# A change to a kernel

A Trainium2 kernel in raw Bass. Each change is traced through the code before it is run; then its result is given, and at the end why.

## The inputs

The reference program's inputs, by name, type and shape:

~~~text
x: float32 [6250, 256]
src: int32 [100000]
dst: int32 [100000]
L0_gnn_Wq: float32 [256, 256]
L0_gnn_bq: float32 [256]
L0_gnn_Wk: float32 [256, 256]
L0_gnn_bk: float32 [256]
L0_gnn_Wv: float32 [256, 256]
L0_gnn_bv: float32 [256]
L0_gnn_Wo: float32 [256, 256]
L0_gnn_bo: float32 [256]
L0_gnn_W1: float32 [256, 512]
L0_gnn_b1: float32 [512]
L0_gnn_W2: float32 [512, 256]
L0_gnn_b2: float32 [256]
L0_gnn_bn1_g: float32 [256]
L0_gnn_bn1_b: float32 [256]
L0_gnn_bn2_g: float32 [256]
L0_gnn_bn2_b: float32 [256]
L1_gnn_w1: float32 [256, 512]
L1_gnn_b1: float32 [512]
L1_gnn_eps1: float32 []
L1_gnn_w2: float32 [512, 512]
L1_gnn_b2: float32 [512]
L1_gnn_eps2: float32 []
L1_gnn_w3: float32 [512, 256]
L1_gnn_b3: float32 [256]
L1_gnn_eps3: float32 []
~~~

## The kernel

This version passes the check below. Parts that the changes do not touch are left out, as marked.

~~~python
import concourse.bass as bass
from concourse import mybir
from contextlib import ExitStack
import itertools
from collections import namedtuple
F32 = mybir.dt.float32
F32R = mybir.dt.float32r
BF16 = mybir.dt.bfloat16
I32 = mybir.dt.int32
ALU = mybir.AluOpType
ACT = mybir.ActivationFunctionType
AX = mybir.AxisListType
N = 6250
E = 100000
D = 256
HEADS = 8
DH = D // HEADS
# ... lines 18 to 20 left out
NB = 125
BLOCKS = N // NB
PAIRS = BLOCKS // 2
# ... lines 24 to 26 left out
T = 17
RE = T * P
TW = D + HEADS
EPP = 800
EP = E // EPP
# ... lines 32 to 48 left out
CUTS = CHUNKS_G
# ... lines 50 to 71 left out
        self.engine, self.sem, self.n = engine, sem, 0
# ... lines 73 to 86 left out
def build(nc, x, src, dst, Wq, bq, Wk, bk, Wv, bv, Wo, bo, W1, b1, W2, b2, g1, be1, g2, be2,
          w1, c1, eps1, w2, c2, eps2, w3, c3, eps3, out):
    edges = nc.dram_tensor("edge_records", (E + RE, REC), I32).ap()
    table0 = nc.dram_tensor("table0", (N, TW), F32).ap()
# ... lines 91 to 98 left out
    with ExitStack() as ctx:
        def sb(name, shape, dt=F32):
            return ctx.enter_context(nc.sbuf_tensor(name, shape, dt))
        banks = [ctx.enter_context(nc.psum_tensor(f"bank{n}", [P, 512], F32)) for n in range(8)]
# ... lines 103 to 135 left out
        bqkv_sb = early_sb("bqkv_sb", [NB, 3 * D])
# ... lines 137 to 140 left out
        def phase_semaphores(phase, clear_later=False):
# ... lines 142 to 147 left out
            def sem(name):
                in_use.append(nc.alloc_semaphore(name))
                return in_use[-1]
            phase.callback(clear)
            return sem
        def first_store(engine, stored):
            n = next(spare_rows)
            engine.dma_start(spare[n:n + 1, :], identity[0:1, :]).then_inc(stored, 16)
        def block_rows(table, b):
            return table[bass.ds(b * NB, NB), :]
# ... lines 158 to 164 left out
        with ExitStack() as phase:
# ... lines 166 to 196 left out
            found = early_tile("found", [EP, CUTS, EPP], I32)
# ... lines 198 to 204 left out
            which = early_tile("which", [EP, 1], I32)
# ... lines 206 to 226 left out
            def _(sp):
# ... lines 228 to 236 left out
                for n, b in enumerate((bq, bk, bv)):
                    sp.dma_start(bqkv_sb[:, n * D:(n + 1) * D], b.partition_broadcast(NB)).then_inc(loaded, 16)
                n_loads = 6
                sp.wait_ge(pair_made, 1)
                sp.dma_start(pairs[0:E // ROW, :].rearrange("(p r) c -> p (r c)", p=EP),
                             pair_all.rearrange("p e c -> p (e c)")).then_inc(pair_stored, 16)
                sp.dma_start(pairs[E // ROW:E // ROW + ROWS, :], pair_tail).then_inc(pair_stored, 16)
# ... lines 244 to 256 left out
            def _(pool):
# ... lines 258 to 285 left out
                for c in range(CUTS):
                    pool.indirect_dma_start(
                        out=found[:, c, :], out_offset=None, in_=dst.rearrange("(p e) -> p e", e=EPP),
# ... lines 289 to 291 left out
            def _(dve):
# ... lines 293 to 303 left out
                order.step(dve.tensor_scalar(which[:, :], node[:, 0:1], -float(GB // 2), 1.0 / GB, ALU.add, ALU.mult))
# ... lines 305 to 310 left out
                order.step(dve.tensor_scalar(cut_row[:, :], cut_row[:, :], float(EP - 1), None, ALU.min))
# ... lines 312 to 314 left out
                order.step(dve.tensor_scalar(whole, own, -float(GD // 2), 1.0 / GD, ALU.add, ALU.mult))
# ... lines 316 to 318 left out
                order.step(dve.tensor_scalar(whole, src_f[:, :], -float(NB // 2), 1.0 / NB, ALU.add, ALU.mult))
                order.step(dve.tensor_copy(high_f[:, :], whole))
                order.step(dve.scalar_tensor_tensor(pair_all[:, :, 0], high_f[:, :], -float(NB), src_f[:, :], ALU.mult, ALU.add))
                order.step(dve.scalar_tensor_tensor(compared, high_f[:, :], float(GD), own, ALU.mult, ALU.add))
                order.step(dve.scalar_tensor_tensor(pair_all[:, :, 1], group_f[:, :], float(CODES - GD), compared, ALU.mult, ALU.add))
# ... lines 324 to 329 left out
                for c in range(CUTS):
                    dve.wait_ge(rows_found[c], 16)
                    order.step(dve.tensor_scalar(below[:, :], found[:, c, :], cut_at[:, c:c + 1], 0.0, ALU.is_lt, ALU.add,
                                                 accum_out=cut_count[:, c:c + 1]))
                order.step(dve.scalar_tensor_tensor(cut_count[:, :], cut_row[:, :], float(EPP), cut_count[:, :], ALU.mult, ALU.add))
                dve.sem_inc(begins_ready, 1)
                begin = cut_count[:, :]
                order.step(dve.tensor_scalar(first_row[:, :], begin, -float(ROW - 1) / 2, 1.0 / ROW, ALU.add, ALU.mult))
                order.step(dve.tensor_copy(first_row_f[:, :], first_row[:, :]))
                order.step(dve.memset(next_first[:, :], float(E)))
                order.step(dve.memset(first_f[:, :], float(E)))
# ... lines 341 to 347 left out
                order.step(dve.scalar_tensor_tensor(over[:, :], first_row_f[:, :], -float(ROW), end_copy[:, :], ALU.mult, ALU.add))
                order.step(dve.tensor_scalar(over[:, :], over[:, :], float(CAP), None, ALU.is_gt))
# ... lines 350 to 358 left out
                for e in range(2):
                    order.step(dve.scalar_tensor_tensor(ends_f[:, e, :], first_f[:, e:e + BLOCKS], -float(E), over_row[:, :], ALU.add, ALU.mult))
                    order.step(dve.tensor_scalar(dense_ends[:, e, :], ends_f[:, e, :], float(E), None, ALU.add))
# ... lines 362 to 382 left out
        with ExitStack() as phase:
# ... lines 384 to 393 left out
            def tile(name, shape, dt=F32):
                return phase.enter_context(nc.sbuf_tensor(f"d_{name}", shape, dt))
# ... lines 396 to 452 left out
            def _(sp):
                sp.dma_start(edges[0:E, :].rearrange("(p e) c -> p (e c)", e=EPP),
                             record_all.bitcast(I32).rearrange("p e c -> p (e c)")).then_inc(records_stored, 16)
                sp.dma_start(edges[E:E + RE, :].rearrange("(p e) c -> p (e c)", e=T),
# ... lines 457 to 496 left out
            def _(act):
                def copy_lists(c):
                    act.wait_ge(lists_turned, c + 1)
                    act.activation(lists[:, c, :, :].rearrange("p k g -> p (k g)"), banks[7][:, 0:2 * CHUNK], ACT.Copy).then_inc(lists_copied, 1)
                copy_lists(0)
                for d in range(DENSE):
                    if d >= 2:
                        act.wait_ge(stage_stored[d % 2], 16 * (d // 2))
                    for h, (g0, g1) in enumerate(HALVES):
# ... lines 506 to 508 left out
                        act.activation(*evict(d, h), ACT.Copy).then_inc(summed_read, 1)
# ... lines 510 to 535 left out
                                          code_hot[at % HOT][:, :], start=True, stop=True).then_inc(pair_summed, 1)
        with ExitStack() as phase:
            sem = phase_semaphores(phase, clear_later=True)
            def pair(name):
                return [sem(f"{name}{s}") for s in range(2)]
            def tiles(name, shape):
                return [phase.enter_context(nc.sbuf_tensor(f"{name}{s}", shape, F32)) for s in range(2)]
# ... lines 543 to 554 stand in the diff
            qk_ps, v_ps, t_ps = banks[0:2], banks[2:4], banks[4:6]
            block = phase.enter_context(nc.Block())
            def over_steps(engine, stages):
                def step(b, j=0):
                    for stage, lag in stages:
                        if 0 <= b - lag < BLOCKS:
                            stage(place(b - lag, j))
# ... lines 562 to 565 left out
                        step(b, j)
                for b in range(BLOCKS - (BLOCKS - 4) % 4, BLOCKS + 4):
                    step(b)
            @block.sync
            def _(sp):
                def load_x(k):
# ... lines 572 to 593 stand in the diff
                    marks["six"] = order.mark(dve.bn_stats(six[k.s][:, :], x_sb[k.t][:, :]))
                def invert(k):
                    dve.wait_ge(std_ready[k.s], k.i + 1)
                    marks["std"] = order.mark(dve.reciprocal(std[k.s][:, :], std[k.s][:, :]))
                def aggregate(k):
                    order.until(marks["six"])
                    dve.bn_aggr(two[k.s][:, :], six[k.s][:, :]).then_inc(var_ready[k.s], 1)
                def normalise(k):
                    dve.wait_ge(norm_turned[k.s], k.i + 1)
                    order.until(marks["std"])
                    dve.tensor_scalar(norm[k.s][:, :], x_sb[k.t][:, :], two[k.s][:, 0:1], std[k.s][:, 0:1],
                                      ALU.subtract, ALU.mult).then_inc(norm_ready[k.s], 1)
                    order.restart()
# ... lines 607 to 615 stand in the diff
                    dve.wait_ge(heads_kept[s], k.i + 1)
                    dve.tensor_reduce(head_sum[s][:, :], qk[s][:, 0:D].rearrange("p (h c) -> p h c", c=DH),
                                      op=ALU.add, axis=AX.X).then_inc(heads_summed[s], 1)
                over_steps(dve, [(statistics, 0), (invert, 1), (aggregate, 0), (normalise, 1), (finish, 3), (sum_heads, 4)])
            @block.gpsimd
            def _(pool):
                def multiply(k):
                    s = k.s
                    pool.wait_ge(qk_ready[s], k.i + 1)
                    pool.tensor_tensor(qk[s][:, 0:D], qk[s][:, 0:D], qk[s][:, D:2 * D], ALU.mult).then_inc(multiplied[s], 1)
                over_steps(pool, [(multiply, 3)])
            @block.scalar
            def _(act):
                for s in range(2):
                    act.sem_inc(hT_ready[s], 1)
# ... lines 631 to 641 stand in the diff
                def keep_columns(k):
                    act.wait_ge(norm_turned[k.s], k.i + 2)
                    if not isinstance(k.i, int) or k.i > 0:
                        act.wait_ge(qkv_ready[k.s], k.i)
                    act.activation(hTs[k.s][:, :, :].rearrange("p k n -> p (k n)"), t_ps[k.s][:, 0:2 * NB], ACT.Relu).then_inc(hTs_ready[k.s], 1)
                    for c in range(2):
# ... lines 648 to 651 left out
            def _(pe):
                for s in range(2):
                    pe.sem_inc(norm_turned[s], 1)
                def turn(k):
                    pe.wait_ge(norm_ready[k.s], k.i + 1)
                    pe.wait_ge(hT_ready[k.s], k.i + 1)
                    for c in range(2):
                        last = pe.transpose(t_ps[k.s][:, c * NB:(c + 1) * NB], norm[k.s][:, c * P:(c + 1) * P], identity[0:NB, 0:NB])
                    last.then_inc(norm_turned[k.s], 1)
                def project(k):
                    pe.wait_ge(hTs_ready[k.s], k.i + 1)
                    pe.wait_ge(row_ready[k.s], k.i + 1)
                    for ps, w in ((qk_ps[k.s][0:NB, :], wqkv_sb[:, :, 0:2 * D]), (v_ps[k.s][0:NB, 0:D], wqkv_sb[:, :, 2 * D:3 * D])):
                        for c in range(2):
                            last = pe.matmul(ps, hTs[k.s][:, c, :], w[:, c, :], start=(c == 0), stop=(c == 1))
                    last.then_inc(qkv_ready[k.s], 1)
                over_steps(pe, [(turn, 1), (project, 2)])
        with ExitStack() as phase:
            sem = phase_semaphores(phase, clear_later=True)
            def pair(name):
                return [sem(f"a_{name}{s}") for s in range(2)]
            def tiles(name, shape, dt=F32):
                return [phase.enter_context(nc.sbuf_tensor(f"a_{name}{s}", shape, dt)) for s in range(2)]
# ... lines 675 to 690 left out
            gathered0 = [t[:, :] for t in tiles("gathered", [P, T * TW])]
# ... lines 692 to 701 left out
            acc, self_row, selfw = tiles("acc", [NB, TW]), tiles("self_row", [NB, D]), tiles("selfw", [NB, HEADS])
            attT = tiles("attT", [P, 2, NB])
            pause = phase.enter_context(nc.sbuf_tensor("a_pause", [P, 1], F32))
            column_bf = phase.enter_context(nc.sbuf_tensor("column_bf", [P, P], BF16))
            selected = tiles("selected", [NB, HEADS + 1])
            self_alpha = phase.enter_context(nc.sbuf_tensor("self_alpha", [NB, BLOCKS, HEADS], F32))
            score_parts = phase.enter_context(nc.sbuf_tensor("score_parts", [NB, BLOCKS, 3, HEADS], BF16))
            score_rest = phase.enter_context(nc.sbuf_tensor("score_rest", [NB, BLOCKS, HEADS], F32))
            turn_ps, acc_ps, mix_ps, node_ps = banks[0:2], banks[2:4], banks[4:6], banks[6:8]
            spread_sum = phase.enter_context(nc.sbuf_tensor("a_spread_sum", [P, T, 2 * HEADS], F32))
            CHUNKS = [(c, min(c + 4, T)) for c in range(0, T, 4)]
            QUARTERS = [(0, 4), (4, 8), (8, 12), (12, T)]
            NQ = len(QUARTERS)
# ... lines 715 to 720 left out
            def edge_range(engine, b):
                lo = engine.value_load(first_edge[0:1, bass.ds(b, 1)], min_val=0, max_val=E)
                hi = engine.value_load(first_edge[0:1, bass.ds(b + 1, 1)], min_val=0, max_val=E)
                return lo, hi
            def counters(engine, name):
                regs = [engine.alloc_register(f"{name}{s}") for s in range(2)]
                for r in regs:
                    engine.reg_mov(r, 0)
                return regs
            def count_of(engine, reg):
                return engine.snap(reg, min_val=0, max_val=MOST)
            def next_round(engine, reg):
                engine.reg_add(reg, reg, 1)
                return engine.snap(reg, min_val=1, max_val=MOST)
            def over_blocks(engine, first_round, more_rounds):
# ... lines 736 to 741 left out
                with engine.Fori(1, PAIRS - 1) as i:
                    one_pair(i)
                one_pair(PAIRS - 1, last=True)
            def in_order_of_use(engine, one_round):
                def first(s, b):
                    lo, hi = edge_range(engine, b)
                    one_round(s, lo)
                def further(s, b):
                    lo, hi = edge_range(engine, b)
# ... lines 751 to 754 left out
                with engine.Fori(0, PAIRS - 1) as i:
# ... lines 756 to 772 left out
            def _(pool):
                rounds = counters(pool, "pool_rounds")
                def gather(s, beside=None):
                    found = None
# ... lines 777 to 779 left out
                    for q, (j0, j1) in enumerate(QUARTERS):
                        for j in range(j0, j1):
                            pool.indirect_dma_start(
                                out=gathered0[s][:, j * TW:(j + 1) * TW], out_offset=None, in_=table0,
# ... lines 784 to 789 left out
                            if j == QUARTERS[0][1] and beside is not None:
                                found = beside()
# ... lines 792 to 795 left out
                    return found
                def further(s, found):
                    lo, hi = found
# ... lines 799 to 802 left out
                with pool.Fori(0, PAIRS - 1) as i:
                    further(0, gather(1, lambda: edge_range(pool, 2 * i)))
                    further(1, gather(0, lambda: edge_range(pool, 2 * i + 1)))
                further(0, gather(1, lambda: edge_range(pool, BLOCKS - 2)))
                further(1, edge_range(pool, BLOCKS - 1))
            @block.vector
            def _(dve):
# ... lines 810 to 832 left out
                def heads(t):
                    return t.unsqueeze(2).broadcast_to([NB, HEADS, DH])
                def by_head(t):
                    return t.rearrange("p (h c) -> p h c", c=DH)
# ... lines 837 to 852 left out
                def scores_of(s):
                    r = count_of(dve, rounds[s])
                    rows = gathered0[s].rearrange("p (j c) -> p j c", c=TW)
                    dve.wait_ge(prepared[s], r)
                    dve.wait_ge(rows_gathered[s], r * GATHERED)
                    order.step(dve.tensor_copy(data[s][:, :, :], rows[:, :, D:TW].rearrange("p j h -> p h j")))
# ... lines 859 to 896 left out
                def shifted_alpha(s, r):
                    rows = gathered0[s].rearrange("p (j c) -> p j c", c=TW)
                    by_edge = spread_sum[:, :, :]
                    for half, (j0, j1), spread in zip(node_ps, HALVES, (first_spread, last_spread)):
# ... lines 901 to 904 left out
                    order.step(dve.tensor_tensor(alpha[s][:, :, :], by_edge[:, :, 0:HEADS], rows[:, :, D:TW], ALU.add))
# ... lines 906 to 908 left out
                def weigh(s, r):
                    rows = gathered0[s].rearrange("p (j c) -> p j c", c=TW)
                    values = rows[:, :, 0:D].rearrange("p j (h c) -> p j h c", c=DH)
                    factors = node_ps[1][:, FACTOR:FACTOR + T * HEADS].rearrange("p (j h) -> p j h", h=HEADS)
                    dve.wait_ge(weights_ready[s], r)
                    for j0, j1 in QUARTERS:
                        dve.tensor_tensor(values[:, j0:j1], values[:, j0:j1],
                                          factors[:, j0:j1, :].unsqueeze(3).broadcast_to([P, j1 - j0, HEADS, DH]),
# ... lines 917 to 924 left out
                def attend(s):
                    dve.wait_ge(quarters_used[s], count_of(dve, rounds[s]) * NQ + NQ)
                    order.step(dve.tensor_tensor(self_row[s][:, :], self_row[s][:, :], acc_ps[s][0:NB, 0:D], ALU.add))
                    order.step(dve.tensor_tensor(selfw[s][:, :], selfw[s][:, :], acc_ps[s][0:NB, D:TW], ALU.add))
                    order.restart()
                    with dve.If(count_of(dve, extra[s]) > 0):
                        order.step(dve.tensor_tensor(self_row[s][:, :], self_row[s][:, :], acc[s][:, 0:D], ALU.add))
                        order.step(dve.tensor_tensor(selfw[s][:, :], selfw[s][:, :], acc[s][:, D:TW], ALU.add))
                        order.step(dve.memset(acc[s][:, :], 0.0))
                        order.restart()
                    dve.reg_mov(extra[s], 0)
# ... lines 936 to 948 left out
                def first_round(s, i, before, done, after):
                    if before is not None:
                        self_shift(*before)
                    r = scores_of(s)
                    if before is not None:
                        self_values(*before)
                    if done is not None:
# ... lines 956 to 958 left out
                    if after is not None:
# ... lines 960 to 963 left out
                    if before is not None:
# ... lines 965 to 1004 left out
            def _(act):
                rounds = counters(act, "act_rounds")
                act.wait_ge(tables_ready, 1)
                def begin_block(s, i):
                    b = 2 * i + s
                    act.wait_ge(block_done[s], i + 1)
                    act.dma_start(self_row[s][:, :], table0[bass.ds(b * NB, NB), 0:D]).then_inc(self_loaded[s], 16)
                    act.activation(run_max[s][:, :], scores[:, bass.ds(b, 1), :].rearrange("p o h -> p (o h)"), ACT.Copy)
                    act.activation(node_parts[s][:, :, 0:HEADS], score_parts[:, bass.ds(b, 1), :, :].rearrange("p o k h -> p (o k) h"),
                                   ACT.Copy).then_inc(block_begun[s], 1)
                def prepare(s):
# ... lines 1016 to 1020 left out
                    act.activation(biasT[s][:, :], mix_ps[s][0:HEADS, P:2 * P], ACT.Copy).then_inc(bias_copied[s], 1)
                    for c, (j0, j1) in enumerate(CHUNKS):
                        act.wait_ge(T_ready[s], before * len(CHUNKS) + c + 1)
                        act.activation(onehotT[s][:, j0:j1, :].rearrange("p j e -> p (j e)"),
                                       turn_ps[c % 2][0:NB, 0:(j1 - j0) * P], ACT.Copy).then_inc(
                                           T_copied[s] if j1 < T else prepared[s], 1)
                    next_round(act, rounds[s])
                def widen(s):
                    r = count_of(act, rounds[s])
                    act.wait_ge(quarters_used[s], r * NQ)
                    act.activation(onehot[s][:, :, :], onehot_bf[s][:, :, 0:NB], ACT.Copy).then_inc(onehot_wide[s], 1)
                def weights(s, joined):
# ... lines 1033 to 1039 left out
                    act.activation(rows[:, :, D:TW], alpha2[s][:, :, :], ACT.Exp).then_inc(sums_weighed[s], 1)
# ... lines 1041 to 1044 left out
                def copy_attended(s, i):
                    act.wait_ge(att_turned[s], i + 1)
                    act.activation(attT[s][:, :, :].rearrange("p k n -> p (k n)"), mix_ps[s][:, 256:256 + 2 * NB],
                                   ACT.Copy).then_inc(att_copied[s], 1)
# ... lines 1049 to 1192 left out
            def pair(name):
                return [sem(f"f_{name}{s}") for s in range(2)]
# ... lines 1195 to 1277 left out
        with ExitStack() as phase:
            sem = phase_semaphores(phase)
            def pair(name):
                return [sem(f"g_{name}{s}") for s in range(2)]
            def tiles(name, shape, count=2):
                return [phase.enter_context(nc.sbuf_tensor(f"g_{name}{s}", shape, F32)) for s in range(count)]
# ... lines 1284 to 1292 left out
            yT, x1_sb, norm, h_sb, upper = (tiles("yT", [P, 2, NB]), tiles("x1_sb", [NB, D], 4), tiles("norm", [NB, D]),
# ... lines 1294 to 1311 left out
            def _(sp):
                def load_x(k):
                    if not isinstance(k.b, int) or k.b >= 4:
                        sp.wait_ge(turned[k.s], k.i)
                    sp.dma_start(x_sb[k.t][:, :], block_rows(x, k.b)).then_inc(x_loaded[k.t], 16)
                over_steps(sp, [(load_x, 0)])
            @block.scalar
            def _(act):
# ... lines 1320 to 1326 left out
                def affine(k):
                    act.wait_ge(turned[k.s], k.i + 1)
                    for m in range(2):
                        last = act.activation(yT[k.s][:, m, :], node_columns(m, k.b), ACT.Identity, bias=shift[:, m:m + 1],
                                              scale=gain[:, m:m + 1])
                    last.then_inc(normed[k.s], 1)
                def keep_x1(k):
# ... lines 1334 to 1337 left out
                    act.activation(x1_sb[k.t][:, :], y_ps[k.s][0:NB, 0:D], ACT.Copy).then_inc(x1_ready[k.s], 1)
# ... lines 1339 to 1342 left out
                def rectify(k):
                    act.wait_ge(centred[k.s], k.i + 2)
                    act.wait_ge(lower_ready[k.s], k.i + 1)
                    act.activation(h_sb[k.s][:, :], norm[k.s][:, :], ACT.Relu).then_inc(h_ready[k.s], 1)
                def keep_upper(k):
                    act.wait_ge(upper_cut[k.s], k.i + 1)
                    act.activation(rows_first[:, bass.ds(k.b, 1), 0:D].rearrange("p o c -> p (o c)"), upper[k.s][:, :],
                                   ACT.Copy).then_inc(upper_ready[k.s], 1)
# ... lines 1351 to 1397 left out
            def _(pool):
                for u in range(4):
                    first_store(pool, x1_stored[u])
                def store_x1(k):
                    wait_apart(pool, x1_ready[k.s], k.i + 2, 2)
                    pool.dma_start(block_rows(x1, k.b), x1_sb[k.t][:, :]).then_inc(x1_stored[k.t], 16)
                def store_rows(k):
                    wait_apart(pool, upper_ready[k.s], k.i + 2, 2)
                    wait_apart(pool, lower_ready[k.s], k.i + 2, 2)
                    pool.dma_start(block_rows(table1, k.b), rows_first[:, bass.ds(k.b, 1), :].rearrange("p o c -> p (o c)")).then_inc(rows_stored, 16)
# ... lines 1408 to 1412 left out
        def mixed_layer(n, table):
# ... lines 1414 to 1418 left out
            with ExitStack() as phase:
                sem = phase_semaphores(phase, clear_later=(n == 0))
                def pair(name):
                    return [sem(f"l{n}_{name}{s}") for s in range(2)]
                def tiles(name, shape, dt=F32, count=2):
                    return [phase.enter_context(nc.sbuf_tensor(f"l{n}_{name}{s}", shape, dt)) for s in range(count)]
                QUARTERS = [(0, 4), (4, 8), (8, 12), (12, T)]
# ... lines 1426 to 1486 left out
                def edge_range(engine, k):
                    if k.dense:
                        ends = [dense_ends[0:1, e, bass.ds(k.b, 1)] for e in range(2)]
                    else:
                        ends = [first_edge[0:1, bass.ds(k.b + e, 1)] for e in range(2)]
                    lo, hi = [engine.value_load(end, min_val=0, max_val=E) for end in ends]
                    return lo, hi
# ... lines 1494 to 1505 left out
                def _(sp):
# ... lines 1507 to 1530 left out
                    def load_own(k):
                        sp.wait_ge(own_used[k.s], k.i + 1)
                        sp.dma_start(own[k.s][:, :], block_rows(table, k.b)).then_inc(own_loaded[k.s], 16)
                        if last_layer:
                            sp.wait_ge(x1_used[k.s], k.i + 1)
                            sp.dma_start(x1_sb[k.s][:, :], block_rows(x1, k.b)).then_inc(x1_loaded[k.s], 16)
# ... lines 1537 to 1579 left out
                def _(dve):
# ... lines 1581 to 1588 left out
                    def onehot_few(k):
                        lo, hi = edge_range(dve, k)
# ... lines 1591 to 1600 left out
                    def onehots(k):
# ... lines 1602 to 1604 left out
                        lo, hi = edge_range(dve, k)
                        with dve.Fori(lo, hi, RE) as at:
# ... lines 1607 to 1618 left out
                            dve.reg_mov(seen[k.t], count_of(dve, used[g]))
# ... lines 1620 to 1656 left out
                def _(act):
                    for s in range(2):
                        act.sem_inc(result_ready[s], 1)
                        first_store(act, stored[s])
# ... lines 1661 to 1668 left out
                    def cast_part(u, c):
# ... lines 1670 to 1672 left out
                        act.activation(part[r][:, 0:h1 - h0, :].rearrange("p h n -> p (h n)"),
                                       packed[r][:, 0:h1 - h0, :].rearrange("p h n -> p (h n)"), ACT.Copy).then_inc(part_cast[r], 1)
# ... lines 1675 to 1680 left out
                    def cast_second(k):
                        if k.dense:
                            for r in range(RING):
                                cast_part(k.u, RING + r)
                            if not isinstance(k.u, int) or k.u < len(DENSE_BLOCKS) - 1:
                                for r in range(RING):
                                    load_part(k, r, PERIOD - GATHERED_AT if k.t == 0 else 1)
                    def copy_turned(k):
                        act.wait_ge(sum_turned[k.s], k.i + 2)
                        act.activation(zT[k.s][:, :, :].rearrange("p k n -> p (k n)"), turn_ps[k.s][:, 0:k_tiles * NB],
                                       ACT.Copy).then_inc(zT_ready[k.s], 1)
# ... lines 1692 to 1696 left out
                    def store(k):
                        s = k.s
                        if not last_layer:
                            act.wait_ge(product[s], k.i + 1)
                            act.wait_ge(stored[s], (k.i + 1) * 16)
                            act.activation(result[s][:, :], product_ps[s][0:NB, 0:width], ACT.Copy).then_inc(result_ready[s], 1)
                        act.wait_ge(result_ready[s], k.i + 2)
                        act.dma_start(block_rows(target, k.b), result[s][:, :]).then_inc(stored[s], 16)
# ... lines 1705 to 1711 left out
                    for s in range(2):
                        act.wait_ge(stored[s], 16 * (PAIRS + 1))
                @block.tensor
                def _(pe):
# ... lines 1716 to 1728 left out
                    def sums(k):
                        total = sum_ps[k.s][0:NB, 0:row_width]
                        lo, hi = edge_range(pe, k)
# ... lines 1732 to 1747 left out
                        else:
                            pe.matmul(total, zeros[:, 0:NB], zeros[:, 0:row_width], start=True, stop=True)
                            with pe.Fori(lo, hi, RE) as at:
# ... lines 1751 to 1753 left out
                                for q, (j0, j1) in enumerate(QUARTERS):
# ... lines 1755 to 1788 left out
        def wide_layer(n, table, w):
            k_tiles = w // P
            with ExitStack() as phase:
                sem = phase_semaphores(phase)
                def pair(name):
                    return [sem(f"l{n}_{name}{s}") for s in range(2)]
                def tiles(name, shape):
                    return [phase.enter_context(nc.sbuf_tensor(f"l{n}_{name}{s}", shape, F32)) for s in range(2)]
                QUARTERS = [(0, 4), (4, 8), (8, 12), (12, T)]
                NQ = len(QUARTERS)
# ... lines 1799 to 1816 left out
                w3_sb = phase.enter_context(nc.sbuf_tensor(f"l{n}_w3_sb", [P, 4, D], F32))
                c2_sb = phase.enter_context(nc.sbuf_tensor(f"l{n}_c2_sb", [NB, HID], F32))
                onehot = tiles("onehot", [P, T, NB])
                gathered = phase.enter_context(nc.sbuf_tensor(f"l{n}_gathered", [P, T * w], F32))[:, :]
                source_rows = tiles("source_rows", [NB, w])
                source_cut = phase.enter_context(nc.sbuf_tensor(f"l{n}_source_cut", [NB, w], F32))
                source = [phase.enter_context(nc.sbuf_tensor(f"l{n}_source{r}", [NB, 2 * w], F32R)) for r in range(2)]
                packed = phase.enter_context(nc.sbuf_tensor(f"l{n}_packed", [P, TABLED, 4 * NB], BF16))
                part = [phase.enter_context(nc.sbuf_tensor(f"l{n}_part{r}", [P, TABLED, NB], F32R)) for r in range(2)]
                few_record = phase.enter_context(nc.sbuf_tensor(f"l{n}_few_record", [OV, REC], I32))
                few_relative = phase.enter_context(nc.sbuf_tensor(f"l{n}_few_relative", [OV, 1], F32))
                few_onehot = phase.enter_context(nc.sbuf_tensor(f"l{n}_few_onehot", [OV, NB], F32))
                few_rows = phase.enter_context(nc.sbuf_tensor(f"l{n}_few_rows", [OV, w], F32))
                sum_ps, turn_ps, product_ps, tabled_ps = banks[0:2], banks[2], banks[3], banks[4:8]
                def tabled(s, i):
                    return s == 1 and isinstance(i, int) and i >= PAIRS - TABLED
                def record_of(s, i):
                    return (i - (PAIRS - TABLED)) % 2 if isinstance(i, int) and i >= PAIRS - TABLED else s
                def total_of(s, i):
                    return tabled_ps[i - (PAIRS - TABLED)] if tabled(s, i) else sum_ps[s]
                def over_steps(engine, stages, beside=None, early=0, ahead=AHEAD):
                    def step(b, j=0):
# ... lines 1839 to 1842 left out
                        if beside is not None and m < BLOCKS:
                            beside(m % 2, m % 4, j + m // 4)
                    first_step = 0
                    if beside is not None:
# ... lines 1847 to 1862 left out
                def edge_range(engine, s, i):
                    b = 2 * i + s
                    if tabled(s, i):
                        ends = [dense_ends[0:1, e, bass.ds(b, 1)] for e in range(2)]
                    else:
                        ends = [first_edge[0:1, bass.ds(b + e, 1)] for e in range(2)]
                    lo, hi = [engine.value_load(end, min_val=0, max_val=E) for end in ends]
                    return lo, hi
                def few_of(engine, reg):
                    return engine.snap(reg, min_val=0, max_val=E)
                def counters(engine, name):
                    regs = [engine.alloc_register(f"{name}{n}_{s}") for s in range(2)]
                    for r in regs:
                        engine.reg_mov(r, 0)
                    return regs
                def counter(engine, name):
                    reg = engine.alloc_register(f"{name}{n}")
                    engine.reg_mov(reg, 0)
                    return reg
                def count_of(engine, reg):
                    return engine.snap(reg, min_val=0, max_val=4 * BLOCKS)
                @block.sync
                def _(sp):
                    rounds = counters(sp, "sp_r")
                    few = counter(sp, "sp_f")
# ... lines 1888 to 1892 left out
                    def load_block(s, i):
                        lo, hi = edge_range(sp, s, i)
# ... lines 1895 to 1901 left out
                                             edges[bass.ds(at, RE), :].rearrange("(p j) c -> p (j c)", j=T)).then_inc(record_loaded[t], 16)
                                sp.reg_add(rounds[t], rounds[t], 1)
                        sp.wait_ge(own_used[s], i + 1)
                        sp.dma_start(own[s][:, :], block_rows(table, 2 * i + s)).then_inc(own_loaded[s], 16)
                    over_steps(sp, [(load_block, 0)])
                @block.gpsimd
# ... lines 1908 to 1913 stand in the diff
                            wait_apart(pool, few_loaded, before * 16 + 16, 16)
                            pool.indirect_dma_start(
                                out=few_rows[:, :], out_offset=None, in_=table,
                                in_offset=bass.IndirectOffsetOnAxis(ap=few_record[:, 0:1], axis=0),
# ... lines 1918 to 1926 stand in the diff
                            wait_apart(pool, record_loaded[t], count_of(pool, rounds[t]) * 16 + 16, 16)
                            before = count_of(pool, filled)
                            for q, (j0, j1) in enumerate(QUARTERS):
                                wait_apart(pool, quarters_used, before * NQ + q + 1, 1)
                                for j in range(j0, j1):
                                    pool.indirect_dma_start(
# ... lines 1933 to 1940 stand in the diff
                    order = InOrder(dve, dve_order)
                    rounds, seen, used = counters(dve, "dve_r"), counters(dve, "dve_s"), counter(dve, "dve_g")
                    for s in range(2):
                        dve.sem_inc(own_used[s], 1)
                        dve.sem_inc(sums_read[s], 1)
                        dve.sem_inc(lower_ready[s], 1)
                    few = counter(dve, "dve_f")
# ... lines 1948 to 1958 left out
                    def rounds_of(s, i):
                        lo, hi = edge_range(dve, s, i)
# ... lines 1961 to 1964 left out
                        with dve.Fori(lo, hi, RE) as at:
# ... lines 1966 to 1975 left out
                            dve.reg_mov(seen[t], count_of(dve, used))
                            order.restart()
                    def split_source(r, a, u):
                        v = u * 2 + a // 2
                        dve.wait_ge(rows_loaded[r], v * 16 + 16)
                        if r == 1 or not isinstance(u, int) or v > 0:
# ... lines 1982 to 1988 left out
                    def finish(s, i):
                        if isinstance(i, int) and i == 0:
# ... lines 1991 to 2011 left out
                def _(act):
                    for s in range(2):
                        act.sem_inc(result_ready[s], 1)
                        act.sem_inc(upper_ready[s], 1)
                        first_store(act, stored[s])
# ... lines 2017 to 2020 left out
                    def store(s, i):
# ... lines 2022 to 2024 left out
                        act.activation(result[s][:, :], product_ps[0:NB, 0:D], ACT.Copy).then_inc(result_ready[s], 1)
                        act.wait_ge(result_ready[s], i + 2)
                        act.dma_start(block_rows(table3, 2 * i + s), result[s][:, :]).then_inc(stored[s], 16)
                    def keep_upper(s, i):
                        act.wait_ge(upper_cut[s], i + 1)
                        act.activation(rows_last[:, bass.ds(2 * i + s, 1), 0:D].rearrange("p o c -> p (o c)"), upper[s][:, :],
                                       ACT.Copy).then_inc(upper_ready[s], 1)
                    def load_parts(u):
                        width = min(4, BLOCKS - 4 * u) * NB if isinstance(u, int) else 4 * NB
                        act.dma_start(packed[:, :, 0:width],
                                      adjacency.rearrange("(d k) p x -> k p d x", k=2)[1, :, PAIRS - TABLED:PAIRS, bass.ds(u * (4 * NB), width)]
                                      ).then_inc(part_loaded, 16)
                    def load_source(r, m):
                        act.dma_start(source_rows[r][:, :], block_rows(table, m)).then_inc(rows_loaded[r], 16)
                    def cast_source(r, a, u):
# ... lines 2040 to 2042 left out
                        act.activation(part[r][:, :, :], packed[:, :, a * NB:(a + 1) * NB], ACT.Copy).then_inc(part_cast[r], 1)
                        act.wait_ge(rows_cut, v * 2 + r + 1)
                        act.activation(source[r][:, 0:w], source_cut[:, :], ACT.Copy).then_inc(upper_cast[r], 1)
                        static = isinstance(u, int)
# ... lines 2047 to 2053 left out
                    def load_weights(s, i):
                        if isinstance(i, int) and i == 0 and s == 0:
# ... lines 2056 to 2061 left out
                    for s in range(2):
                        act.wait_ge(stored[s], 16 * (PAIRS + 1))
                @block.tensor
                def _(pe):
                    rounds, emptied = counters(pe, "pe_r"), counter(pe, "pe_g")
# ... lines 2067 to 2070 left out
                    few = counter(pe, "pe_f")
# ... lines 2072 to 2074 left out
                    def rounds_of(s, i):
                        rows = gathered.rearrange("p (j c) -> p j c", c=w)
                        total = total_of(s, i)
                        lo, hi = edge_range(pe, s, i)
# ... lines 2079 to 2086 left out
                        else:
# ... lines 2088 to 2090 left out
                            with pe.Fori(lo, hi, RE) as at:
                                pe.wait_ge(onehot_ready[t], count_of(pe, rounds[t]) + 1)
                                before = count_of(pe, emptied)
                                for q, (j0, j1) in enumerate(QUARTERS):
# ... lines 2095 to 2105 left out
                    def source_sums(r, a, u):
                        v = u * 2 + a // 2
                        first = isinstance(u, int) and u == 0 and a == 0
# ... lines 2109 to 2116 left out
                    def turn(s, i):
                        pe.wait_ge(z_ready[s], i + 1)
                        if s == 1 or not isinstance(i, int) or i > 0:
# ... lines 2120 to 2123 left out
                    def down(s, i):
                        if isinstance(i, int) and i == 0:
# ... lines 2126 to 2134 left out
        rows_last = ctx.enter_context(nc.sbuf_tensor("rows_last", [NB, BLOCKS, 2 * D], F32R))
# ... lines 2136 to 2156 left out
~~~

## The check

Each version is built for the chip and then run in the instruction-level simulator with its race detector on. The run must end, and the outputs must be finite and agree with the reference within bounds. A version can fail by a data race, a semaphore race, a deadlock, NaN or inf, wrong values, a read of memory that it has not written, or a refusal by the build. The simulator fills memory that was never written with NaN and refuses most reads of bytes that still belong to an earlier tile. The race detector takes semaphore waits and drains, with what follows from them, as order. Queue order serves between TensorE's matmuls and transposes, except in the row-tile case below; on another engine it does not order a compute instruction's write after an earlier compute instruction's read, whatever the distance. It also counts as data races, when nothing orders them, two engines on one PSUM bank and 32-partition quadrant, reads included; two matmuls from different row tiles of one tiling mode into one bank and quadrant; and two Pool instructions in which different Q7 cores both read or both write the same 16 partitions, the cores being counted from each operand's start partition. A wait on an engine's compute instruction covers its earlier compute instructions. Most reads of SBUF or PSUM bytes last written under another tensor's name are refused, padding included.

## Change 1, to the kernel above

~~~diff
--- before.py
+++ after.py
@@ -543,12 +543,14 @@
             x_loaded = [sem(f"x_loaded{u}") for u in range(4)]
             var_ready, std_ready = pair("var_ready"), pair("std_ready")
             norm_ready, norm_turned, hT_ready, hTs_ready = pair("norm_ready"), pair("norm_turned"), pair("hT_ready"), pair("hTs_ready")
-            qkv_ready, row_ready, row_stored = pair("qkv_ready"), pair("row_ready"), pair("row_stored")
+            qkv_ready, row_ready = pair("qkv_ready"), pair("row_ready")
+            row_stored = [sem(f"row_stored{u}") for u in range(4)]
             qk_ready, multiplied, heads_summed, heads_kept = (pair("qk_ready"), pair("multiplied"), pair("heads_summed"),
                                                               pair("heads_kept"))
             dve_order = sem("dve_order2")
             x_sb = [phase.enter_context(nc.sbuf_tensor(f"x_sb{u}", [NB, D], F32)) for u in range(4)]
-            norm, row, qk = tiles("norm", [NB, D]), tiles("row", [NB, TW]), tiles("qk", [NB, 2 * D])
+            norm, qk = tiles("norm", [NB, D]), tiles("qk", [NB, 2 * D])
+            row = [phase.enter_context(nc.sbuf_tensor(f"row{u}", [NB, TW], F32)) for u in range(4)]
             hTs = tiles("hTs", [P, 2, NB])
             six, two = tiles("six", [NB, 6]), tiles("two", [NB, 2])
             std, head_sum = tiles("std", [NB, 1]), tiles("head_sum", [NB, HEADS])
@@ -572,22 +574,23 @@
                     if not isinstance(k.b, int) or k.b >= 4:
                         sp.wait_ge(norm_ready[k.s], k.i - 1)
                     sp.dma_start(x_sb[k.t][:, :], block_rows(x, k.b)).then_inc(x_loaded[k.t], 16)
-                for s in range(2):
-                    first_store(sp, row_stored[s])
+                for u in range(4):
+                    first_store(sp, row_stored[u])
                 def store_row(k):
                     wait_apart(sp, row_ready[k.s], k.i + 2, 2)
                     wait_apart(sp, heads_kept[k.s], k.i + 2, 2)
-                    sp.dma_start(block_rows(table0, k.b), row[k.s][:, :]).then_inc(row_stored[k.s], 16)
+                    sp.dma_start(block_rows(table0, k.b), row[k.t][:, :]).then_inc(row_stored[k.t], 16)
                 for b in range(2):
                     load_x(place(b))
                 over_steps(sp, [(load_x, -2), (store_row, 4)])
-                for s in range(2):
-                    sp.wait_ge(row_stored[s], 16 * (PAIRS + 1))
+                for u in range(4):
+                    sp.wait_ge(row_stored[u], 16 * (len(range(u, BLOCKS, 4)) + 1))
             @block.vector
             def _(dve):
                 order = InOrder(dve, dve_order)
                 for s in range(2):
                     dve.sem_inc(row_ready[s], 1)
+                    dve.sem_inc(heads_summed[s], 1)
                 marks = {}
                 def statistics(k):
                     dve.wait_ge(x_loaded[k.t], k.u * 16 + 16)
@@ -607,9 +610,10 @@
                 def finish(k):
                     s = k.s
                     dve.wait_ge(qkv_ready[s], k.i + 1)
-                    dve.wait_ge(row_stored[s], (k.i + 1) * 16)
+                    dve.wait_ge(row_stored[k.t], (k.u + 1) * 16)
+                    dve.wait_ge(heads_summed[s], k.i + 1)
                     dve.tensor_tensor(qk[s][:, :], qk_ps[s][0:NB, :], bqkv_sb[:, 0:2 * D], ALU.add).then_inc(qk_ready[s], 1)
-                    dve.tensor_tensor(row[s][:, 0:D], v_ps[s][0:NB, 0:D], bqkv_sb[:, 2 * D:3 * D], ALU.add).then_inc(row_ready[s], 1)
+                    dve.tensor_tensor(row[k.t][:, 0:D], v_ps[s][0:NB, 0:D], bqkv_sb[:, 2 * D:3 * D], ALU.add).then_inc(row_ready[s], 1)
                 def sum_heads(k):
                     s = k.s
                     dve.wait_ge(multiplied[s], k.i + 1)
@@ -631,11 +635,11 @@
                     act.sem_inc(heads_kept[s], 1)
                 def keep_heads(k):
                     s = k.s
-                    act.wait_ge(heads_summed[s], k.i + 1)
+                    act.wait_ge(heads_summed[s], k.i + 2)
                     act.activation(scores[:, bass.ds(k.b, 1), :].rearrange("p o h -> p (o h)"), head_sum[s][:, :], ACT.Copy,
                                    scale=float(DH) ** -0.5)
-                    act.wait_ge(row_stored[s], (k.i + 1) * 16)
-                    act.activation(row[s][:, D:TW], head_sum[s][:, :], ACT.Copy, scale=float(DH) ** -0.5).then_inc(heads_kept[s], 1)
+                    act.wait_ge(row_stored[k.t], (k.u + 1) * 16)
+                    act.activation(row[k.t][:, D:TW], head_sum[s][:, :], ACT.Copy, scale=float(DH) ** -0.5).then_inc(heads_kept[s], 1)
                 def deviation(k):
                     act.wait_ge(var_ready[k.s], k.i + 1)
                     act.activation(std[k.s][:, :], two[k.s][:, 1:2], ACT.Sqrt, bias=eps_ln[0:NB, :]).then_inc(std_ready[k.s], 1)
@@ -1908,6 +1912,15 @@
                 def _(pool):
                     rounds, filled = counters(pool, "pool_r"), counter(pool, "pool_g")
                     few = counter(pool, "pool_f")
+                    bounds = [counter(pool, "pool_lo"), counter(pool, "pool_hi")]
+                    def load_next(s, i):
+                        if isinstance(i, int) and 2 * i + s + 1 >= BLOCKS:
+                            return None
+                        return edge_range(pool, 1 - s, i + s)
+                    def keep(found):
+                        if found is not None:
+                            for reg, end in zip(bounds, found):
+                                pool.reg_mov(reg, end)
                     def gather_few(lo, hi):
                         with pool.Fori(lo, hi, OV) as at:
                             before = few_of(pool, few)
@@ -1918,9 +1931,10 @@
                             ).then_inc(few_gathered, 16)
                             pool.reg_add(few, few, 1)
                     def gather(s, i):
-                        lo, hi = edge_range(pool, s, i)
+                        lo, hi = [pool.snap(reg, min_val=0, max_val=E) for reg in bounds]
                         if tabled(s, i):
                             gather_few(lo, hi)
+                            keep(load_next(s, i))
                             return
                         t = record_of(s, i)
                         with pool.Fori(lo, hi, RE) as at:
@@ -1933,8 +1947,12 @@
                                         out=gathered[:, j * w:(j + 1) * w], out_offset=None, in_=table,
                                         in_offset=bass.IndirectOffsetOnAxis(ap=record[t][:, j, 0:1], axis=0),
                                     ).then_inc(rows_gathered[q], 16)
+                                    if j == QUARTERS[2][1]:
+                                        found = load_next(s, i)
                             pool.reg_add(rounds[t], rounds[t], 1)
                             pool.reg_add(filled, filled, 1)
+                        keep(found)
+                    keep(edge_range(pool, 0, 0))
                     over_steps(pool, [(gather, 0)])
                 @block.vector
                 def _(dve):
~~~

### Trace

1. Hunks, in order.
   - Semaphores and tiles of the projection phase: `row_stored` goes from a pair to four. `row` goes from two tiles to four of [125, 264] F32, which adds 2 × 1056 = 2112 bytes per partition. `norm` and `qk` stay in pairs.
   - SP: four `first_store` calls, `store_row` indexed by `k.t`, four final waits. DVE: an extra `dve.sem_inc(heads_summed[s], 1)`.
   - `finish`: waits on `row_stored[k.t]` by `k.u`, new wait on `heads_summed[s]`, writes `row[k.t][:, 0:D]`.
   - `keep_heads`: threshold on `heads_summed` up by one; `row_stored` and `row` by `k.t`.
   - Wide layer, Pool: registers `bounds`, helpers `load_next` and `keep`, `gather` takes its range from `bounds`, the next range is read during quarter 3, and a preload before `over_steps`.

2. Index meaning. `x_sb[k.t]` with `k.u * 16 + 16` is the existing four-slot use, so block b has t = b % 4 and u = b // 4, with s = b % 2 and i = b // 2. The new waits use the same fields, inside loops that already carry them at lags 0 and 1. `over_steps` calls `place(b - lag, j)` for every stage, so lags 3 and 4 get their fields the same way.

3. `row_stored` counts. `first_store` gives each semaphore 16. Block 0 (t=0, u=0) waits for 16, met by the first store. Block 4 (t=0, u=1) waits for 32, which needs the store of block 0. Block 26 (t=2, u=6) waits for 112, which is the first store plus blocks 2, 6, 10, 14, 18, 22. Block 49 (t=1, u=12) waits for 208 = 16 × 13, which is the first store plus blocks 1 to 45.
   The final waits use `len(range(u, BLOCKS, 4)) + 1`: 13, 13, 12, 12 blocks for u = 0 to 3, hence 224, 224, 208, 208. The counts agree.

4. Can two DMAs be in flight on one `row_stored[t]`, the case the Trainium skill warns about for a shared DMA semaphore? The store of block b waits `row_ready[k.s], k.i + 2`. That increment comes from `finish(b)`, which waited `row_stored[k.t], (k.u + 1) * 16`. The earlier DMA on that slot is therefore complete before the next is issued. The first store on slot t is covered the same way by u = 0. Closed by that wait in `finish`.

5. Reuse of `row[t]`. DVE writes columns 0:256 and ACT writes 256:264, both behind the full count for the block four earlier. SP reads all 264 columns after `row_ready` ≥ i+2 and `heads_kept` ≥ i+2, each seeded with 1, so both writers of block i are covered. No column is read unwritten.

6. What did the removed two-slot wait order besides `row`? Formerly `finish(b)` waited for the store of b-2, which waited for `heads_kept` of b-2, hence for `sum_heads(b-2)`. That held back the overwrite of `qk[s]` until the DVE read of it had ended. Is that write-after-read now open? Queue order on DVE does not serve.
   The new line is `dve.wait_ge(heads_summed[s], k.i + 1)`. With a seed of 1, i=0 passes at once; i=1 needs `sum_heads` of i=0; i=24 needs 25, the seed plus i = 0 to 23. That instruction had itself waited for `multiplied[s]`, so Pool's read and write of `qk[s]` are covered too.

7. Can that wait block its own queue? At step b the DVE runs `finish(b-3)` and then `sum_heads(b-4)`. `finish(b-3)` needs `sum_heads(b-5)`, issued at step b-1. That one needs `multiplied` of b-5, which follows `qk_ready` from `finish(b-5)` at step b-2. It also needs `heads_kept` of b-7, from an ACT instruction needing only `sum_heads(b-7)` and the store of b-11. No cycle appears among these; the ACT stage list is left out, but it is unchanged and its new waits ask for an older store than before.

8. `heads_summed` threshold on ACT. Seed 1, then block i brings it to i+2, and ACT waits `k.i + 2`. The seed is not mistaken for block 0. All increments are from DVE; the seed precedes every `tensor_reduce`, and each later `tensor_reduce` on that slot waits for `heads_kept`, so it follows ACT's wait. No two increments compete. Overwrite of `head_sum[s]` still waits `heads_kept[s], k.i + 1`.

9. PSUM and other buffers. `project` waits `row_ready[s]` ≥ i+1, which comes after both PSUM reads in `finish` of the previous block on that slot. `qk_ps` and `v_ps` keep this guard. For `two[s]`, `aggregate` waits on the mark of a `bn_stats` issued after the earlier `normalise`; it never used `row_stored`. SP may now lag by up to four blocks, while its loads still wait `norm_ready[k.s], k.i - 1`.

10. `first_store` takes two more items of `spare_rows`. The size of `spare` is left out, so whether two more rows fit cannot be settled here.

11. Wide layer: does `bounds` hold the right block? `keep(edge_range(pool, 0, 0))` runs first, so block 0 gets its own range. After block b, `load_next` reads (1-s, i+s): (0,0) gives (1,0); (1,0) gives (0,1); (0,21) gives (1,21). The last block (1,24) has 2·24+1+1 = 50 ≥ 50 and returns None, so index 51 of `first_edge` is not read.

12. Tabled blocks. `tabled_ps` has four banks, so TABLED is 4 and the tabled blocks are 43, 45, 47, 49. The range kept while at 42 must come from `dense_ends`. `edge_range` tests `tabled(1, 21)`, true only if i is an int. Could block 42 be dynamic while 43 is static? The `beside(m % 2, m % 4, j + m // 4)` call suggests steps grouped by four, and with groups on multiples of four 42 and 43 (40 to 43) fall together. The loop bounds are left out. For 43, `gather_few` runs first and then `keep(load_next(1, 21))` gives 44 from `first_edge`.

13. Register lifetime. `lo, hi` are snapped from `bounds` before the loop, and `keep` rewrites `bounds` only after it, so the loop limit is not changed underway. `found` is read at j == 12, which QUARTERS (12, 17) contains; with two trips it is loaded twice with equal values.
    With zero trips, `found` would hold nothing valid. An ordinary block averages 100000 / 50 = 2000 edges against RE = 2176, so one or two trips are expected; a zero-trip block needs 125 nodes with no incoming edge. That is a real fragility, reached only by such a graph.

14. Order of the reads. `first_edge` and `dense_ends` were already read by Pool in this phase through the same function, and no printed line of the phase writes them. Moving a read one block earlier therefore meets no writer. The two added registers per call are a small load on Pool.

15. Weighing. The riskiest access is `finish` overwriting `qk[s]` now that the two-slot store no longer holds it back; `dve.wait_ge(heads_summed[s], k.i + 1)` closes it. What remains is an empty block, the unseen group bounds before block 43, and the unseen size of `spare`. None is shown to fail, so a pass is forecast.

Verdict before the run: it passes the check (chance of passing: 84 in 100).

### Result

The version passed the check.

## Why change 1 passed

A near version failed with a data race:

~~~text
RaceCondition: Single-core race (core 0)
WRITE(qk0) without proper synchronization with prior op READ(qk0) which is DVE instruction #1972, but this WRITE is only synchronized with DVE instructions through #1969.
Prior Instruction I-7831 : DVE TensorReduce wait:S[heads_kept0]>=24 out=[dt.float32@head_sum0_set:[[8, 125], [1, 8]]] in=[dt.float32@qk0_set:[[512, 125], [32, 8], [1, 32]]] op=AluOpType.add axis=AxisListType.X  update:S[heads_summed0]++1
[cut]
~~~

From that version to this one:

~~~diff
--- before.py
+++ after.py
@@ -591,4 +591,5 @@
                 for s in range(2):
                     dve.sem_inc(row_ready[s], 1)
+                    dve.sem_inc(heads_summed[s], 1)
                 marks = {}
                 def statistics(k):
@@ -611,4 +612,5 @@
                     dve.wait_ge(qkv_ready[s], k.i + 1)
                     dve.wait_ge(row_stored[k.t], (k.u + 1) * 16)
+                    dve.wait_ge(heads_summed[s], k.i + 1)
                     dve.tensor_tensor(qk[s][:, :], qk_ps[s][0:NB, :], bqkv_sb[:, 0:2 * D], ALU.add).then_inc(qk_ready[s], 1)
                     dve.tensor_tensor(row[k.t][:, 0:D], v_ps[s][0:NB, 0:D], bqkv_sb[:, 2 * D:3 * D], ALU.add).then_inc(row_ready[s], 1)
@@ -634,5 +636,5 @@
                 def keep_heads(k):
                     s = k.s
-                    act.wait_ge(heads_summed[s], k.i + 1)
+                    act.wait_ge(heads_summed[s], k.i + 2)
                     act.activation(scores[:, bass.ds(k.b, 1), :].rearrange("p o h -> p (o h)"), head_sum[s][:, :], ACT.Copy,
                                    scale=float(DH) ** -0.5)
~~~

The easiest place to break is `qk[s]`. In the kernel before the change, `finish` waited `dve.wait_ge(row_stored[s], (k.i + 1) * 16)`: the store of the block two earlier. That store waited for `heads_kept` of that block, which ACT signals only after `heads_summed`, so after the `tensor_reduce` reading `qk[s]`. With four `row` tiles, `row_stored[k.t]` only reaches back four blocks, and that chain no longer covers the reduce two blocks back.

The change puts the order back directly. `dve.wait_ge(heads_summed[s], k.i + 1)` stands before the `qk[s]` write; the seed `dve.sem_inc(heads_summed[s], 1)` lets i = 0 through, and ACT's threshold rises to `k.i + 2` to match.

The near version lacks exactly these lines. Its message names the WRITE of `qk0` and the prior `TensorReduce` I-7831, which waits `heads_kept0` >= 24, so i = 23, block 46; the write is likely `finish` of block 48, being ordered only through DVE #1969 against #1972. Both run on DVE. The rule, from the check's statement, is that queue order outside TensorE does not order a compute instruction's write after an earlier compute instruction's read.

On a chip. No chip run of this version is shown, and a pass in the simulator leaves that open.

The trace in hindsight. The forecast was right. Step 6 decided it: it found the order that the old two-slot wait gave to `qk[s]` and closed it by the new wait; its count of 25 for i = 24 is right. Steps 7, 10 and 12 rested partly on left-out lines (the ACT stage list, the size of `spare`, the group bounds before block 43), and step 9 partly on the left-out `InOrder` helper behind `order.until(marks["six"])`; the lines that guard `two[s]` are printed. The pass settles the spare rows and the range kept for block 43 in the simulator. Step 13's empty block is not run.

To carry over. When a buffer's slots go from two to four, list what else its old reuse wait ordered, here the DVE read of `qk[s]` before its overwrite, and find the wait that now does so.
